# A change to a kernel

A Trainium2 kernel in raw Bass. Each change is traced through the code before it is run; then its result is given, and at the end why.

## The inputs

The reference program's inputs, by name, type and shape:

~~~text
L0_attn_a_inputs_q: float32 [8, 512, 256]
L0_attn_a_Wq: float32 [256, 256]
L0_attn_a_bq: float32 [256]
L0_attn_a_Wk: float32 [256, 256]
L0_attn_a_bk: float32 [256]
L0_attn_a_Wv: float32 [256, 256]
L0_attn_a_bv: float32 [256]
L0_attn_a_Wo: float32 [256, 256]
L0_attn_a_bo: float32 [256]
L0_attn_b_in_proj_w: float32 [1024, 256]
L0_attn_b_conv_w: float32 [512, 512, 4]
L0_attn_b_conv_b: float32 [512]
L0_attn_b_dt_w: float32 [512, 512]
L0_attn_b_dt_b: float32 [512]
L0_attn_b_A_log: float32 [512, 16]
L0_attn_b_D: float32 [512]
L0_attn_b_B_w: float32 [16, 512]
L0_attn_b_C_w: float32 [16, 512]
L0_attn_b_out_w: float32 [256, 512]
L0_ffn_Wr: float32 [256, 8]
L0_ffn_br: float32 [8]
L0_ffn_W1: float32 [8, 256, 512]
L0_ffn_b1: float32 [8, 512]
L0_ffn_W2: float32 [8, 512, 256]
L0_ffn_b2: float32 [8, 256]
~~~

## The kernel

This version passes the check below. Parts that the changes do not touch are left out, as marked.

~~~python
from contextlib import ExitStack
import concourse.bass as bass
from concourse import mybir
P = 128
BATCH, SEQ, D = 8, 512, 256
TOK = BATCH * SEQ
NCH = TOK // P
CPB = SEQ // P
KD = D // P
HEAD = 16
HPT = P // HEAD
E, HID = 8, 512
KH = HID // P
# ... lines 14 to 19 stand in the diff
F32R = mybir.dt.float32r
I32 = mybir.dt.int32
U32 = mybir.dt.uint32
ALU = mybir.AluOpType
ACT = mybir.ActivationFunctionType
AX = mybir.AxisListType
ds = bass.DynSlice
# ... lines 27 to 44 left out
AT_BANKS = ((6, 0, 3), (7, 3, 3), (1, 6, 2))
C_ID, C_TRI, C_ONE, C_BLK = 0, P, 2 * P, 3 * P
C_RST = 4 * P
C_THR = C_RST + E * NCH
# ... lines 49 to 55 stand in the diff
        def S(name):
            if name not in sems:
                sems[name] = ctx.enter_context(nc.semaphore(name))
# ... lines 59 to 68 stand in the diff
        blk = cst[:, C_BLK:C_BLK + P]
        heads = cst[:, C_BLK:C_BLK + P].rearrange("p (h m) -> p h m", h=HPT)[:, :, 0]
        tapw = sb("tapw", [P, TAPS, KD, DI])
        zw = sb("zw", [P, KD, DI])
        dtw = sb("dtw", [P, KI, DI])
        bcw = sb("bcw", [P, KI, 2 * NS])
        outw = sb("outw", [P, KI, D])
        a_neg = sb("a_neg", [P, KI, NS])
        mvec = sb("mvec", [P, 3, KI])
        far = sb("far", [P, KI * NS])
        far_sum = sb("far_sum", [P, 1])
        far_flag = sb("far_flag", [P, 1], I32)
        stack = sb("stack", [2 * 2 * NS, 2 * NS], F32R)
# ... lines 82 to 91 stand in the diff
                self.at = at
            def take(self, n):
                v = arena[:, self.at:self.at + n]
                self.at += n
                assert self.at <= AR, self.at
                return v
        fs = Space(0)
        w1 = fs.take(E * KD * HID).rearrange("p (e k h) -> p e k h", e=E, k=KD)
        w2 = fs.take(E * KH * D).rearrange("p (e k d) -> p e k d", e=E, k=KH)
        b2 = fs.take(E * D).rearrange("p (e d) -> p e d", e=E)
        FEED = fs.at
        s = Space(FEED)
        wqkv = s.take(KD * 3 * D).rearrange("p (k n) -> p k n", k=KD)
        wo = s.take(KD * D).rearrange("p (k n) -> p k n", k=KD)
        bkv = s.take(2 * D)
        bo = s.take(D)
        bq = s.take(KD)
        a_xn = s.take(CPB * D).rearrange("p (c d) -> p c d", c=CPB)
        a_xt = s.take(KD * SEQ).rearrange("p (k t) -> p k t", k=KD)
        a_eq = s.take(KD * SEQ).rearrange("p (k t) -> p k t", k=KD)
        a_rq = s.take(KD * SEQ).rearrange("p (k t) -> p k t", k=KD)
        a_qf = s.take(KD * SEQ).rearrange("p (k t) -> p k t", k=KD)
        a_k = s.take(CPB * D).rearrange("p (c d) -> p c d", c=CPB)
        a_ek = s.take(CPB * D).rearrange("p (c d) -> p c d", c=CPB)
        a_v = s.take(CPB * KD * (P + 1)).rearrange("p (c k n) -> p c k n", c=CPB, k=KD)
        a_kv = s.take(KD * (P + HPT)).rearrange("p (k n) -> p k n", k=KD)
# ... lines 118 to 127 stand in the diff
        r_mx, r_se, r_m2, r_pf = [s.take(NCH) for _ in range(4)]
        r_tl, r_te, r_ba = [s.take(E) for _ in range(3)]
        assert s.at <= AR - KI * (DI + D)
# ... lines 131 to 137 stand in the diff
        t_y = [s.take(D) for _ in range(2)]
        s = Space(AR - KI * (DI + D))
        cw = s.take(KI * DI).rearrange("p (k n) -> p k n", k=KI)
        ipw = s.take(KI * D).rearrange("p (k n) -> p k n", k=KI)
        s = Space(0)
        m_u, m_dt, m_sz = [[s.take(KI * SEQ).rearrange("p (k t) -> p k t", k=KI) for _ in range(2)]
                           for _ in range(3)]
        m_w = s.take(KI * SEQ).rearrange("p (k t) -> p k t", k=KI)
        m_xn = s.take(CPB * D).rearrange("p (c d) -> p c d", c=CPB)
        m_xt = s.take(KD * (SEQ + PAD)).rearrange("p (k t) -> p k t", k=KD)
        m_a = [s.take(KI * SEQ).rearrange("p (k t) -> p k t", k=KI) for _ in range(2)]
        m_b = [s.take(KI * SEQ).rearrange("p (k t) -> p k t", k=KI) for _ in range(4)]
        m_q = s.take(KI * SEQ).rearrange("p (k t) -> p k t", k=KI)
        m_y = s.take(KI * SEQ).rearrange("p (k t) -> p k t", k=KI)
# ... lines 152 to 159 stand in the diff
        def load_ffn(eng, r):
            for e in range(E):
                eng.dma_start(w1[:, e], T["W1"][e].rearrange("(k p) h -> p k h", p=P)).then_inc(S(f"ld_ffn{r}"), 16)
                eng.dma_start(w2[:, e], T["W2"][e].rearrange("(k p) d -> p k d", p=P)).then_inc(S(f"ld_ffn{r}"), 16)
            eng.dma_start(b2, T["b2"].partition_broadcast(P)).then_inc(S(f"ld_ffn{r}"), 16)
        LD_FFN = 16 * (2 * E + 1)
        @block.sync
        def _(sp):
            xin = T["x"].rearrange("b (c p) d -> p b c d", p=P)
            for b in range(BATCH):
                if b == 1:
                    sp.dma_start(cst[:, :], T["cst"]).then_inc(S("ld_cst"), 16)
                sp.dma_start(x[:, b * CPB:(b + 1) * CPB, :], xin[:, b]).then_inc(S(f"ld_x{min(b, 1)}"), 16)
            sp.wait_ge(S("ld_x1"), 16 * (BATCH - 1))
            load_ffn(sp, 0)
            sp.wait_ge(S("a_xupd"), BATCH)
            sp.wait_ge(S("xs_zeroed"), 16)
            sp.dma_start(ipw, T["ip_x"].rearrange("(k p) d -> p k d", p=P)).then_inc(S("ld_ipw"), 16)
            for k in range(TAPS):
                if k:
                    sp.wait_ge(S("tap_mm"), KD * k)
                sp.dma_start(cw, T["conv"][k].rearrange("(k p) d -> p k d", p=P)).then_inc(S(f"ld_cw{k}"), 16)
# ... lines 182 to 219 stand in the diff
                xv = x[:, ds(CPB * b, CPB) if not isinstance(b, int) else slice(CPB * b, CPB * b + CPB), :]
                g.tensor_tensor(xv, xv, bo.unsqueeze(1).to_broadcast([P, CPB, D]), ALU.add).then_inc(S("a_bias"), 1)
            g.wait_ge(S("ld_a"), 16 * 7)
            a_bias(0)
            with g.Fori(1, BATCH) as b:
                a_bias(b)
            def scatter(r):
                g.wait_ge(S(f"f{r}_pos"), 1)
                if r == 0:
# ... lines 229 to 258 stand in the diff
            def pairs(b):
                for p in range(NS // 2):
                    n = 2 * p
                    for st in (n, n + 1):
                        if st in POOL_C:
                            g.wait_ge(S("m_scan"), NS * b + st + 1)
                            g.wait_ge(S("m_cs"), NPC * b + pool_c(st) + 1)
                            g.tensor_tensor(m_b[st % 4], m_b[st % 4], m_c[pool_c(st) % 2].unsqueeze(1).to_broadcast([P, KI, SEQ]),
                                            ALU.mult).then_inc(S("m_cp"), 1)
                    g.wait_ge(S("m_c"), NVC * b + n + 2 - pool_c(n + 2))
                    g.wait_ge(S("m_cp"), NPC * b + pool_c(n + 2))
                    g.wait_ge(S("m_nsum"), (NS // 2) * b + p)
                    g.tensor_tensor(m_q, m_b[n % 4], m_b[(n + 1) % 4], ALU.add).then_inc(S("m_q"), 1)
            pairs(0)
# ... lines 273 to 280 stand in the diff
            a.dma_start(wqkv[:, :, D:2 * D], T["Wk"].rearrange("(k p) n -> p k n", p=P)).then_inc(S("ld_a"), 16)
            a.dma_start(wqkv[:, :, 2 * D:3 * D], T["Wv"].rearrange("(k p) n -> p k n", p=P)).then_inc(S("ld_a"), 16)
            a.dma_start(wo, T["Wo"].rearrange("(k p) n -> p k n", p=P)).then_inc(S("ld_a"), 16)
            a.dma_start(bkv, T["bkv"].partition_broadcast(P)).then_inc(S("ld_a"), 16)
            a.dma_start(bo, T["bo"].partition_broadcast(P)).then_inc(S("ld_a"), 16)
            a.dma_start(bq, T["bq"]).then_inc(S("ld_a"), 16)
            a.dma_start(wr[:, :, :], T["Wr"].rearrange("(k p) e -> p k e", p=P)).then_inc(S("ld_r"), 16)
            a.dma_start(br[:, :], T["br"].partition_broadcast(P)).then_inc(S("ld_r"), 16)
            a.dma_start(b1t[:, :, :], T["b1"]).then_inc(S("ld_r"), 16)
            a.wait_ge(S("ld_x1"), 16 * (BATCH - 1))
            for dst, name in ((zw, "zw"), (dtw, "dtw"), (bcw, "bcw"), (outw, "outw")):
                a.dma_start(dst[:, :, :], T[name].rearrange("(k p) n -> p k n", p=P)).then_inc(S("ld_m"), 16)
            a.dma_start(a_neg[:, :, :], T["A_log"]).then_inc(S("ld_m"), 16)
            a.dma_start(mvec[:, :, :], T["mvec"]).then_inc(S("ld_m"), 16)
            def xt_copy(b):
                a.wait_ge(S("a_tr"), b + 1)
                if not (isinstance(b, int) and b == 0):
# ... lines 298 to 301 left out
            def attention(b, before, more):
                a.wait_ge(S("a_q"), b + 1)
                if not (isinstance(b, int) and b == 0):
                    a.wait_ge(S("a_qf"), b)
                for k in range(KD):
                    a.activation(a_eq[:, k, :], ps[2 + k][:, :], ACT.Exp, bias=bq[:, k:k + 1])
                    last = a.activation(a_rq[:, k, :], ps[2 + k][:, :], ACT.Relu, bias=bq[:, k:k + 1])
# ... lines 309 to 312 left out
                if not (isinstance(b, int) and b == 0):
                    a.wait_ge(S("a_kf"), b)
                a.activation(a_ek, a_k, ACT.Exp).then_inc(S("a_ek"), 1)
                if more:
# ... lines 317 to 331 left out
            def feed(r):
                for b in range(BATCH):
                    a.wait_ge(S(f"f{r}_tr"), b + 1)
# ... lines 335 to 338 left out
                    last.then_inc(S(f"f{r}_xt"), 1)
# ... lines 340 to 352 left out
                def xt(par, n):
                    a.wait_ge(S(f"f{r}_tr{par}"), n + 1)
                    a.wait_ge(S(f"f{r}_h{par}"), n)
                    a.activation(t_xt[par], ps[par][:, 0:KD * P].rearrange("p (k t) -> p k t", k=KD), ACT.Copy)\
                        .then_inc(S(f"f{r}_xt{par}"), 1)
                def relu(e, par, n):
                    a.wait_ge(S(f"f{r}_ht{par}"), n + 1)
                    a.wait_ge(S(f"f{r}_ymm{par}"), n)
                    for k in range(KH):
                        last = a.activation(t_ht[par][:, k, :], ps[4 + par][:, k * P:(k + 1) * P], ACT.Relu,
                                            bias=b1t[:, row(e), k:k + 1].rearrange("p a b -> p (a b)"))
# ... lines 364 to 367 left out
                H = TILES // 2
# ... lines 369 to 371 left out
                def turn(i, more):
                    relu(expert(2 * i), 0, i)
                    xt(0, i + 1)
                    relu(expert(2 * i + 1), 1, i)
                    if more:
                        xt(1, i + 1)
# ... lines 378 to 383 left out
            def m_xtcopy(n):
                a.wait_ge(S("m_tr"), n + 1)
# ... lines 386 to 405 left out
            def m_sigmoid(n, par):
                a.wait_ge(S("m_th"), KI * n + KI)
                a.activation(m_dt[par], m_dt[par], ACT.Copy, bias=0.5, scale=0.5).then_inc(S("m_dt0"), 1)
# ... lines 409 to 421 left out
            def m_scan(b, par, more):
                def decays(st):
                    n = NS * b + st
                    if not (isinstance(b, int) and n < 2):
# ... lines 426 to 431 left out
                for st in range(NS):
# ... lines 433 to 437 left out
                    a.activation(m_b[st % 4], m_b[st % 4], ACT.Copy, bias=1e-6).then_inc(S("m_eps"), 1)
                    if st in POOL_C:
                        a.wait_ge(S("m_cb"), n + 1)
                        i = pool_c(st)
                        if not (isinstance(b, int) and NPC * b + i < 2):
                            a.wait_ge(S("m_cp"), NPC * b + i - 1)
                        a.activation(m_c[i % 2], ps[3][:, :], ACT.Copy).then_inc(S("m_cs"), 1)
                    if st == 0:
                        m_zevac(b, par, KI - 1)
# ... lines 447 to 453 stand in the diff
            m_scan(0, 0, True)
            with a.Fori(0, (BATCH - 2) // 2) as i:
                m_scan(2 * i + 1, 1, True)
                m_scan(2 * i + 2, 0, True)
# ... lines 458 to 460 left out
        def _(v):
            chain = S("v_chain")
            count = [0]
            def link(ins):
                count[0] += 1
                ins.then_inc(chain, 1)
                v.wait_ge(chain, count[0])
            def row_stats(c):
                return v.bn_stats(out=stats[:, row(c), :].rearrange("p a s -> p (a s)"),
                                  in_=x[:, row(c), :].rearrange("p a d -> p (a d)"))
            def layer_norm_scales(lo=0, hi=NCH):
                me, m2e, mo, m2o = [stats[:, lo:hi, i] for i in (1, 2, 4, 5)]
                d, q, var, t = [w[:, lo:hi] for w in nw]
                v.tensor_tensor(d, me, mo, ALU.subtract)
                v.tensor_tensor(q, me, mo, ALU.add)
                link(v.tensor_tensor(t, m2e, m2o, ALU.add))
                v.tensor_scalar(mean[:, lo:hi], q, 0.5, None, ALU.mult)
                link(v.tensor_scalar(var, t, 1.0 / D, LN_EPS, ALU.mult, ALU.add))
                link(v.tensor_tensor(q, d, d, ALU.mult))
                link(v.scalar_tensor_tensor(out=d, in0=q, scalar=0.25, in1=var, op0=ALU.mult, op1=ALU.add))
                y = rstd[:, lo:hi]
                link(v.tensor_scalar(y.bitcast(I32), d.bitcast(I32), -0.5, 1597463007.0, ALU.mult, ALU.add))
                for _ in range(4):
                    link(v.tensor_tensor(q, y, y, ALU.mult))
                    link(v.scalar_tensor_tensor(out=t, in0=q, scalar=-0.5, in1=d, op0=ALU.mult, op1=ALU.mult))
                    link(v.scalar_tensor_tensor(out=y, in0=t, scalar=1.5, in1=y, op0=ALU.add, op1=ALU.mult))
            def ln_apply(out, c):
                return v.tensor_scalar(out, x[:, row(c), :].rearrange("p a d -> p (a d)"), mean[:, row(c)],
                                       rstd[:, row(c)], ALU.subtract, ALU.mult)
            def first_stats(lo, hi):
                for c in range(lo, hi):
                    last = row_stats(c)
                link(last)
                layer_norm_scales(lo, hi)
# ... lines 495 to 500 left out
            def a_kvbias(b):
                if not (isinstance(b, int) and b == 0):
                    v.wait_ge(S("a_kvmm"), b)
                for c in range(CPB):
# ... lines 505 to 507 left out
                    v.tensor_tensor(a_k[:, c, :], ps[4 + c % 2][:, 0:D], bkv[:, 0:D], ALU.add).then_inc(S("a_kb"), 1)
# ... lines 509 to 514 left out
            def a_normalise(b):
# ... lines 516 to 524 left out
                v.reciprocal(a_nr, a_nr).then_inc(S("a_nrec"), 1)
# ... lines 526 to 539 left out
            def a_mask(b):
                v.wait_ge(S("a_kvmm"), b + 1)
                for k in range(KD):
                    g = ps[4][:, k * (P + 1):(k + 1) * (P + 1)]
                    v.tensor_tensor(a_kv[:, k, 0:P], g[:, 0:P], blk, ALU.mult)
                    last = v.tensor_scalar(a_kv[:, k, P:P + HPT], heads, g[:, P:P + 1], None, ALU.mult)
                last.then_inc(S("a_mask"), 1)
            def a_update(b):
                v.wait_ge(S("a_ymm"), b + 1)
                v.wait_ge(S("a_bias"), b + 1)
                for h in range(2):
                    c = CPB * b + 2 * h
                    xv = x[:, ds(c, 2) if not isinstance(b, int) else slice(c, c + 2), :]
                    last = v.tensor_tensor(xv, ps[6 + h][:, :].rearrange("p (c d) -> p c d", c=2), xv, ALU.add)
                last.then_inc(S("a_xadd"), 1)
                v.wait_ge(S("a_xadd"), b + 1)
                for c in range(CPB):
                    last = row_stats(CPB * b + c)
                last.then_inc(S("a_xupd"), 1)
            def attention(b, before, more):
                if more:
# ... lines 561 to 570 left out
            first_stats(0, CPB)
            a_norm(0)
            v.wait_ge(S("ld_x1"), 16 * (BATCH - 1))
            first_stats(CPB, NCH)
            v.wait_ge(S("ld_a"), 16 * 7)
            v.wait_ge(S("ld_cst"), 16)
            v.wait_ge(S("a_vone"), 1)
            attention(0, False, True)
            with v.Fori(1, BATCH - 1) as b:
                attention(b, True, True)
            attention(BATCH - 1, True, False)
            a_normalise(BATCH - 1)
            a_update(BATCH - 1)
            v.wait_ge(S("xs_zeroed"), 16)
# ... lines 585 to 594 stand in the diff
                tot, cum = r_tot.rearrange(ec, e=E), r_cum.rearrange(ec, e=E)
                v.wait_ge(S("ld_r"), 16 * 3)
                v.wait_ge(S(f"f{r}_lgmm"), BATCH)
                v_log = ps[7][:, 0:NCH * E].rearrange(ce, e=E)
                link(v.tensor_tensor(lg, v_log, br[:, :].unsqueeze(1).to_broadcast([P, NCH, E]), ALU.add))
                link(v.tensor_reduce(r_mx, lg, AX.X, ALU.max))
                top = r_mx.unsqueeze(2).to_broadcast([P, NCH, E])
                link(v.tensor_tensor(eq, lg, top, ALU.is_equal))
                v.tensor_tensor(lg, lg, top, ALU.subtract).then_inc(S(f"f{r}_lg"), 1)
                link(v.tensor_tensor(eq, eq, cst[:, C_DESC:C_DESC + E].unsqueeze(1).to_broadcast([P, NCH, E]), ALU.mult))
                link(v.tensor_reduce(r_m2, eq, AX.X, ALU.max))
                v.tensor_tensor(oh, eq, r_m2.unsqueeze(2).to_broadcast([P, NCH, E]), ALU.is_equal)\
# ... lines 607 to 613 stand in the diff
                                          op0=ALU.mult, op1=ALU.add))
                link(v.tensor_tensor(r_cmp.rearrange(ec, e=E), cum[:, :, NCH - 1:NCH].to_broadcast([P, E, NCH]),
                                     cst[:, C_THR:C_THR + NCH].unsqueeze(1).to_broadcast([P, E, NCH]), ALU.is_gt))
                link(v.tensor_reduce(r_tl, r_cmp.rearrange(ec, e=E), AX.X, ALU.add))
                link(v.tensor_tensor_scan(out=r_te, data0=ones[:, 0:E], data1=r_tl, initial=0.0,
                                          op0=ALU.mult, op1=ALU.add))
                v.tensor_tensor(r_ba, r_te, r_tl, ALU.subtract)
                link(v.tensor_tensor(cum, cum, tot, ALU.subtract))
                link(v.tensor_scalar(r_ba, r_ba, float(P), -1.0, ALU.mult, ALU.add))
                link(v.tensor_tensor(cum, cum, r_ba.unsqueeze(2).to_broadcast([P, E, NCH]), ALU.add))
                link(v.tensor_tensor(pm, ps[5][:, 0:NCH * E].rearrange(ce, e=E), r_cum.rearrange("p (e c) -> p c e", e=E),
                                     ALU.add))
                link(v.tensor_tensor(pm, pm, oh, ALU.mult))
                link(v.tensor_reduce(r_pf, pm, AX.X, ALU.add))
                v.tensor_copy(pos[:, :], r_pf)
                c2 = r_cmp2.rearrange("p (j e) -> p j e", e=E)
                link(v.tensor_tensor(c2, cst[:, C_IOTA:C_IOTA + 40].unsqueeze(2).to_broadcast([P, 40, E]),
                                     r_te.unsqueeze(1).to_broadcast([P, 40, E]), ALU.is_ge))
                link(v.tensor_reduce(r_te40, c2, AX.X, ALU.add))
                v.tensor_scalar(tile_e[:, :], r_te40, float(E - 1), None, ALU.min).then_inc(S(f"f{r}_pos"), 1)
                def hid(par, n):
# ... lines 635 to 685 stand in the diff
                v.wait_ge(S("m_dt1"), n + 1)
                v.tensor_tensor(m_w, m_dt[par], m_u[par], ALU.mult).then_inc(S("m_w"), 1)
            def m_bclo(n, par):
                v.wait_ge(S("m_bchi"), n + 1)
                v.tensor_tensor(m_bc[par][2 * NS:4 * NS, :], ps[0][0:2 * NS, :], m_bc[par][0:2 * NS, :].bitcast(F32),
                                ALU.subtract).then_inc(S("m_bclo"), 1)
            def m_gate(n, par, o):
                v.wait_ge(S("m_zth"), KI * n + o + 1)
                v.scalar_tensor_tensor(out=m_sz[par][:, o, :], in0=m_sz[par][:, o, :], scalar=1.0,
                                       in1=ps[Z_BANK[o]][:, :], op0=ALU.add, op1=ALU.mult).then_inc(S("m_sz"), 1)
            def m_final(b, par):
                v.wait_ge(S("m_nsum"), (NS // 2) * (b + 1))
                v.wait_ge(S("m_sz"), KI * (b + 1))
                for k in range(KI):
                    last = v.scalar_tensor_tensor(out=m_y[:, k, :], in0=m_u[par][:, k, :], scalar=mvec[:, 2, k:k + 1],
                                                  in1=ps[4 + k][:, :], op0=ALU.mult, op1=ALU.add)
                last.then_inc(S("m_y0"), 1)
                v.wait_ge(S("m_y0"), b + 1)
                v.scalar_tensor_tensor(out=m_y, in0=m_y, scalar=0.5, in1=m_sz[par], op0=ALU.mult, op1=ALU.mult)\
                    .then_inc(S("m_y"), 1)
            def m_update(b, h):
                v.wait_ge(S("m_omm"), 2 * b + h + 1)
                c = CPB * b + 2 * h
                xv = x[:, ds(c, 2) if not isinstance(c, int) else slice(c, c + 2), :]
                v.tensor_tensor(xv, ps[h][:, :].rearrange("p (c d) -> p c d", c=2), xv, ALU.add)\
# ... lines 711 to 714 left out
                for c in range(CPB):
                    last = row_stats(CPB * b + c)
                last.then_inc(S("m_stat"), 1)
            def m_db(b, par, st):
# ... lines 719 to 722 left out
                elif not (isinstance(b, int) and b == 0):
# ... lines 724 to 726 left out
            def m_scan(b, par, before, more, clip):
                def scan(st):
# ... lines 729 to 734 left out
                    v.tensor_tensor_scan(out=bt, data0=m_a[st % 2].rearrange("p k t -> p (k t)"), data1=bt,
                                         initial=0.0, op0=ALU.mult, op1=ALU.add).then_inc(S("m_scan"), 1)
# ... lines 737 to 740 left out
                def c_product(st):
# ... lines 742 to 744 left out
                    v.tensor_tensor(m_b[st % 4], m_b[st % 4], ps[3][:, :].unsqueeze(1).to_broadcast([P, KI, SEQ]),
                                    ALU.mult).then_inc(S("m_c"), 1)
                def others(st):
                    if st == 0:
                        if more:
                            m_norm(b + 1)
# ... lines 751 to 755 left out
                    if more and st == NS - 2:
                        m_dtw(b + 1, 1 - par)
                        m_bclo(b + 1, 1 - par)
                    if more and st in GATE_AT:
                        m_gate(b + 1, 1 - par, GATE_AT.index(st))
                for st in range(0, NS, 2):
# ... lines 762 to 771 left out
                    elif more:
# ... lines 773 to 776 left out
            def m_all(clip):
                m_scan(0, 0, False, True, clip)
                with v.Fori(0, (BATCH - 2) // 2) as i:
# ... lines 780 to 786 stand in the diff
            m_bclo(0, 0)
            m_gate(0, 0, 2)
            v.wait_ge(S("m_w"), 1)
# ... lines 790 to 800 left out
        def _(t):
            def turned(bank, src, k, n):
                return t.transpose(bank, src[:, k * P:(k + 1) * P], ident)
            def a_turn(b):
                t.wait_ge(S("a_xn"), b + 1)
                if not (isinstance(b, int) and b == 0):
                    t.wait_ge(S("a_xt"), b)
                for k in range(KD):
                    for c in range(CPB):
                        last = turned(ps[k][:, c * P:(c + 1) * P], a_xn[:, c, :], k, c)
# ... lines 811 to 818 left out
            def a_keyvalue(b):
                for c in range(CPB):
                    if c >= 2:
                        t.wait_ge(S("a_kb"), CPB * b + c - 1)
                    for k in range(KD):
                        last = t.matmul(ps[4 + c % 2][:, :], a_xt[:, k, c * P:(c + 1) * P], wqkv[:, k, D:3 * D],
                                        start=(k == 0), stop=(k == KD - 1))
                    last.then_inc(S("a_kvp"), 1)
            def a_attend(b):
# ... lines 828 to 831 left out
                for bank, u0, n in AT_BANKS:
                    for u in range(u0, u0 + n):
                        c, k = u // KD, u % KD
                        at = (u - u0) * (P + HPT)
# ... lines 836 to 852 left out
            def a_out(b):
                t.wait_ge(S("a_ot"), b + 1)
                for c in range(CPB):
                    for k in range(KD):
                        last = t.matmul(ps[6 + c // 2][:, (c % 2) * D:(c % 2) * D + D], a_ot[:, k, c * P:(c + 1) * P],
                                        wo[:, k, :], start=(k == 0), stop=(k == KD - 1))
                last.then_inc(S("a_ymm"), 1)
            def attention(b, before, more):
# ... lines 861 to 867 left out
                if more:
                    a_turn(b + 1)
                a_kvmm(b)
            t.wait_ge(S("ld_cst"), 16)
# ... lines 872 to 875 left out
            with t.Fori(1, BATCH - 1) as b:
# ... lines 877 to 881 left out
            def feed(r):
# ... lines 883 to 887 left out
                for b in range(BATCH):
                    t.wait_ge(S(f"f{r}_xn"), b + 1)
                    if b >= 2:
# ... lines 891 to 897 stand in the diff
                logits(r, BATCH - 1)
                t.wait_ge(S(f"f{r}_oh"), 1)
                t.matmul(ps[5][:, 0:NCH * E], tri, r_oh, start=True, stop=True)
                t.matmul(ps[6][:, 0:NCH * E], ones, r_oh, start=True, stop=True).then_inc(S(f"f{r}_rank"), 1)
                if r == 0:
                    t.wait_ge(S("ld_ipw"), 16)
                    for k in range(TAPS):
                        t.wait_ge(S(f"ld_cw{k}"), 16)
                        for d in range(KD):
# ... lines 907 to 909 left out
                            for c in range(KI):
                                last = t.matmul(ps[n % 2][:, :], ipw[:, c, d * P:(d + 1) * P], cw[:, c, :],
                                                start=(c == 0), stop=(c == KI - 1))
# ... lines 913 to 922 stand in the diff
                                        min_val=0, max_val=E - 1)
                def first(j, par, n):
                    e = expert(j)
                    t.wait_ge(S(f"f{r}_xt{par}"), n + 1)
# ... lines 927 to 932 left out
                def turn_hidden(par, n):
                    t.wait_ge(S(f"f{r}_hc{par}"), n + 1)
                    t.wait_ge(S(f"f{r}_relu{par}"), n)
                    for k in range(KH):
                        last = turned(ps[4 + par][:, k * P:(k + 1) * P], t_h[par], k, 0)
                    last.then_inc(S(f"f{r}_ht{par}"), 1)
                def second(j, par, n):
                    e = expert(j)
                    t.wait_ge(S(f"f{r}_relu{par}"), n + 1)
                    t.wait_ge(S(f"f{r}_y{par}"), n)
                    for k in range(KH):
                        last = t.matmul(ps[6 + par][:, 0:D], t_ht[par][:, k, :],
                                        w2[:, row(e), k, :].rearrange("p a h -> p (a h)"),
                                        start=(k == 0), stop=(k == KH - 1))
                    last.then_inc(S(f"f{r}_ymm{par}"), 1)
                H = TILES // 2
# ... lines 949 to 953 left out
                def turn(i, more):
                    turn_hidden(0, i)
                    first(2 * i + 1, 1, i)
                    tr(0, i + 1)
                    second(2 * i, 0, i)
                    turn_hidden(1, i)
                    first(2 * i + 2, 0, i + 1)
                    if more:
                        tr(1, i + 1)
                    second(2 * i + 1, 1, i)
# ... lines 964 to 969 left out
            def logits(r, b):
                t.wait_ge(S(f"f{r}_xt"), b + 1)
# ... lines 972 to 978 left out
            def m_turn(n):
                t.wait_ge(S("m_xn"), n + 1)
# ... lines 981 to 984 left out
                last.then_inc(S("m_tr"), 1)
# ... lines 986 to 1071 left out
            def m_scan(b, par, before, more):
                m_par[0] = 1 - par
                for q in range(2 * NS):
# ... lines 1075 to 1092 left out
                    if more:
                        m_pre(b + 1, q)
                    if more and q == 2 * NS - 1:
                        spread_b(b + 1, 1 - par, 1)
            t.wait_ge(S("m_far"), 1)
            t.matmul(ps[7][:, 0:1], ones, far_sum[:, :], start=True, stop=True).then_inc(S("m_farsum"), 1)
# ... lines 1099 to 1105 left out
            with t.Fori(0, (BATCH - 2) // 2) as i:
# ... lines 1107 to 1113 left out
def kernel(**inputs):
    import numpy as np
# ... lines 1116 to 1118 left out
    def a(name):
        return np.asarray(inputs[name])
    def cols(v):
        return v.reshape(-1, P).T
    cst = np.zeros((P, C_ALL), np.float32)
    i = np.arange(P)
    cst[:, C_ID:C_ID + P] = i[:, None] == i
    cst[:, C_TRI:C_TRI + P] = i[:, None] <= i
    cst[:, C_ONE:C_ONE + P] = 1
    cst[:, C_BLK:C_BLK + P] = i[:, None] // HEAD == i // HEAD
    cst[:, C_RST:C_RST + E * NCH] = np.arange(E * NCH) % NCH != 0
# ... lines 1130 to 1135 stand in the diff
        "cst": cst,
        "x": a("L0_attn_a_inputs_q"),
        "Wq": a("L0_attn_a_Wq"), "Wk": a("L0_attn_a_Wk"), "Wv": a("L0_attn_a_Wv"), "Wo": a("L0_attn_a_Wo"),
        "bq": cols(a("L0_attn_a_bq")),
        "bkv": np.concatenate([a("L0_attn_a_bk"), a("L0_attn_a_bv")]),
# ... lines 1141 to 1145 left out
        "zw": a(B + "in_proj_w")[DI:2 * DI].T,
        "conv": a(B + "conv_w").transpose(2, 1, 0),
        "dtw": a(B + "dt_w").T,
        "bcw": np.concatenate([a(B + "B_w"), a(B + "C_w")]).T,
        "outw": a(B + "out_w").T,
        "A_log": a(B + "A_log").reshape(KI, P, NS).transpose(1, 0, 2),
        "mvec": np.stack([cols(a(B + "conv_b")), cols(a(B + "dt_b")), cols(a(B + "D"))], 1),
    }
    nc = bacc.Bacc("TRN2", target_bir_lowering=False, num_devices=1)
    T, feed = {}, {}
    for name, v in arrays.items():
        v = np.ascontiguousarray(v)
        feed[f"in_{name}"] = v
        T[name] = nc.dram_tensor(f"in_{name}", v.shape, mb.dt.from_np(v.dtype), kind="ExternalInput").ap()
    T["out"] = nc.dram_tensor("out_x", (BATCH, SEQ, D), mb.dt.float32, kind="ExternalOutput").ap()
    build(nc, T)
    r = run(nc, [feed], core_ids=[0])
    return r.results[0]["out_x"]
~~~

## The check

Each version is built for the chip and then run in the instruction-level simulator with its race detector on. The run must end, and the outputs must be finite and agree with the reference within bounds. A version can fail by a data race, a semaphore race, a deadlock, NaN or inf, wrong values, a read of memory that it has not written, or a refusal by the build. The simulator fills memory that was never written with NaN and refuses most reads of bytes that still belong to an earlier tile.

## Change 1, to the kernel above

~~~diff
--- before.py
+++ after.py
@@ -14,6 +14,7 @@
 DI, NS, TAPS = 512, 16, 4
 KI = DI // P
 TILES = NCH + E - 1
+TURNS = TILES // 2
 PAD = TAPS - 1
 LN_EPS, NORM_EPS = 1e-5, 1e-6
 F32 = mybir.dt.float32
@@ -49,7 +50,10 @@
 C_DESC = C_THR + NCH
 C_IOTA = C_DESC + E
 C_STK = C_IOTA + 40
-C_ALL = C_STK + 32
+C_TOK = C_STK + 32
+C_ALL = C_TOK + NCH
+X_MEAN, X_RSTD, X_PMAX, X_TOK = D, D + 1, D + 2, D + 3
+XW = D + 4
 def build(nc, T):
     with ExitStack() as ctx:
         sems = {}
@@ -59,10 +63,11 @@
             return sems[name]
         def sb(name, shape, dt=F32):
             return ctx.enter_context(nc.sbuf_tensor(name, shape, dt))
-        x = sb("x", [P, NCH, D])
+        x_all = sb("x", [P, NCH, XW])
+        x = x_all[:, :, 0:D]
+        mean, rstd, pmax = [x_all[:, :, i] for i in (X_MEAN, X_RSTD, X_PMAX)]
         cst = sb("cst", [P, C_ALL])
         stats = sb("stats", [P, NCH, 6])
-        mean, rstd = sb("mean", [P, NCH]), sb("rstd", [P, NCH])
         nw = [sb(f"nw{i}", [P, NCH]) for i in range(4)]
         ident = cst[:, C_ID:C_ID + P]
         tri, ones = cst[:, C_TRI:C_TRI + P], cst[:, C_ONE:C_ONE + P]
@@ -82,10 +87,9 @@
         wr = sb("wr", [P, KD, E])
         br = sb("br", [P, E])
         b1t = sb("b1t", [P, E, KH])
-        pmax = sb("pmax", [P, NCH])
         pos = sb("pos", [P, NCH], U32)
         tile_e = sb("tile_e", [P, 40], I32)
-        AR = 34000
+        AR = 33900
         arena = sb("arena", [P, AR])
         class Space:
             def __init__(self, at):
@@ -118,10 +122,9 @@
         a_nr = s.take(CPB * KD * HPT)
         a_o = s.take(CPB * D).rearrange("p (c d) -> p c d", c=CPB)
         a_ot = s.take(KD * SEQ).rearrange("p (k t) -> p k t", k=KD)
-        zeros = s.take(D)
+        pad = s.take(XW)
         s = Space(FEED)
-        f_xn = s.take(NCH * D).rearrange("p (c d) -> p c d", c=NCH)
-        f_gather = f_xn
+        f_xn = [s.take(CPB * D).rearrange("p (c d) -> p c d", c=CPB) for _ in range(2)]
         tail = s.at
         f_xt = [s.take(KD * SEQ).rearrange("p (k t) -> p k t", k=KD) for _ in range(2)]
         r_lg, r_eq, r_ex, r_oh, r_pm, r_tot, r_cum, r_cmp = [s.take(NCH * E) for _ in range(8)]
@@ -131,7 +134,8 @@
         s = Space(tail)
         r_cmp2, r_te40 = s.take(40 * E), s.take(40)
         s = Space(tail)
-        t_x = [s.take(D) for _ in range(2)]
+        t_x = [s.take(XW) for _ in range(4)]
+        t_n = [s.take(D) for _ in range(2)]
         t_xt = [s.take(KD * P).rearrange("p (k t) -> p k t", k=KD) for _ in range(2)]
         t_h = [s.take(HID) for _ in range(2)]
         t_ht = [s.take(HID).rearrange("p (k t) -> p k t", k=KH) for _ in range(2)]
@@ -152,8 +156,8 @@
         m_c = [s.take(SEQ) for _ in range(2)]
         m_bc = [sb(f"m_bc{i}", [4 * NS, SEQ], F32R) for i in range(2)]
         ps = [ctx.enter_context(nc.psum_tensor(f"ps{i}", [P, 512], F32)) for i in range(8)]
-        xs = nc.dram_tensor("sorted_rows", (TILES * P, D), F32, kind="Internal").ap()
-        ys = [nc.dram_tensor(f"sorted_results{r}", (TILES * P, D), F32, kind="Internal").ap() for r in range(2)]
+        xs = nc.dram_tensor("sorted_rows", (TILES * P, XW), F32, kind="Internal").ap()
+        x_mid = nc.dram_tensor("residual", (TOK + 1, D), F32, kind="Internal").ap()
         block = ctx.enter_context(nc.Block())
         def row(c):
             return ds(c, 1) if not isinstance(c, int) else slice(c, c + 1)
@@ -182,38 +186,47 @@
             def tiles_loop(r):
                 def at(j):
                     return xs[j * P:(j + 1) * P] if isinstance(j, int) else xs[ds(j * P, P)]
-                def load(j, par):
-                    sp.dma_start(t_x[par], at(j)).then_inc(S(f"f{r}_x{par}"), 16)
-                H = TILES // 2
+                def load(k, kpar, par):
+                    j = 2 * k + par
+                    if not (isinstance(k, int) and k < 2):
+                        sp.wait_ge(S(f"f{r}_st{par}"), 16 * (k - 1))
+                    sp.dma_start(t_x[2 * kpar + par], at(j)).then_inc(S(f"f{r}_x{2 * kpar + par}"), 16)
                 sp.wait_ge(S(f"f{r}_scat"), 16 * NCH)
-                load(0, 0)
-                load(1, 1)
-                def turn(i, more):
-                    sp.wait_ge(S(f"f{r}_tr0"), i + 1)
-                    load(2 * i + 2, 0)
-                    if more:
-                        sp.wait_ge(S(f"f{r}_tr1"), i + 1)
-                        load(2 * i + 3, 1)
-                turn(0, True)
-                with sp.Fori(1, H - 1) as i:
-                    turn(i, True)
-                turn(H - 1, False)
+                for k in (0, 1):
+                    load(k, k, 0)
+                    load(k, k, 1)
+                with sp.Fori(1, (TURNS - 1) // 2) as i:
+                    for kpar in range(2):
+                        load(2 * i + kpar, kpar, 0)
+                        load(2 * i + kpar, kpar, 1)
+                load(TURNS - 1, 0, 0)
+                load(TURNS - 1, 0, 1)
+                load(TURNS, 1, 0)
             tiles_loop(0)
+            sp.wait_ge(S("f0_st0"), 16 * (TURNS + 1))
+            sp.wait_ge(S("f0_st1"), 16 * TURNS)
+            for b in range(BATCH):
+                sp.dma_start(x[:, b * CPB:(b + 1) * CPB, :],
+                             x_mid[b * SEQ:(b + 1) * SEQ].rearrange("(c p) d -> p c d", p=P))\
+                    .then_inc(S(f"ld_mid{min(b, 1)}"), 16)
             sp.wait_ge(S("m_xupd"), 2 * BATCH)
             load_ffn(sp, 1)
             tiles_loop(1)
-            out = T["out"].rearrange("b (c p) d -> p b c d", p=P)
-            for b in range(BATCH):
-                sp.wait_ge(S("f1_xupd"), b + 1)
-                sp.dma_start(out[:, b], x[:, b * CPB:(b + 1) * CPB, :]).then_inc(S("out_done"), 16)
-            sp.wait_ge(S("out_done"), 16 * BATCH)
+            sp.wait_ge(S("f1_st0"), 16 * (TURNS + 1))
+            sp.wait_ge(S("f1_st1"), 16 * TURNS)
         @block.gpsimd
         def _(g):
             g.memset(a_v[:, :, :, P:P + 1], 1.0).then_inc(S("a_vone"), 1)
-            g.memset(zeros, 0.0).then_inc(S("zero"), 1)
+            g.memset(pad, 0.0).then_inc(S("zero"), 1)
             g.wait_ge(S("zero"), 1)
+            g.wait_ge(S("ld_cst"), 16)
+            g.tensor_copy(x_all[:, :, X_TOK:X_TOK + 1].bitcast(U32), cst[:, C_TOK:C_TOK + NCH].unsqueeze(2))\
+                .then_inc(S("tok"), 1)
+            g.tensor_scalar(pad[:, X_TOK:X_TOK + 1].bitcast(U32), pad[:, X_TOK:X_TOK + 1], float(TOK), None, ALU.add)\
+                .then_inc(S("tok"), 1)
+            g.wait_ge(S("tok"), 2)
             g.wait_ge(S("ld_x1"), 16 * (BATCH - 1))
-            g.dma_start(xs.rearrange("(n p) d -> p n d", p=P), zeros.unsqueeze(1).to_broadcast([P, TILES, D]))\
+            g.dma_start(xs.rearrange("(n p) d -> p n d", p=P), pad.unsqueeze(1).to_broadcast([P, TILES, XW]))\
                 .then_inc(S("xs_zeroed"), 16)
             def a_bias(b):
                 g.wait_ge(S("a_xn"), b + 1)
@@ -229,30 +242,22 @@
                     g.wait_ge(S("xs_zeroed"), 16)
                 for c in range(NCH):
                     g.indirect_dma_start(out=xs, out_offset=bass.IndirectOffsetOnAxis(ap=pos[:, c:c + 1], axis=0),
-                                         in_=f_xn[:, c, :], in_offset=None).then_inc(S(f"f{r}_scat"), 16)
-            def store_tiles(r):
-                def store(j, par, n):
-                    g.wait_ge(S(f"f{r}_y{par}"), n)
-                    g.dma_start(ys[r][j * P:(j + 1) * P] if isinstance(j, int) else ys[r][ds(j * P, P)],
-                                t_y[par]).then_inc(S(f"f{r}_st{par}"), 16)
-                H = TILES // 2
-                store(0, 0, 1)
-                store(1, 1, 1)
-                with g.Fori(1, H) as i:
-                    store(2 * i, 0, i + 1)
-                    store(2 * i + 1, 1, i + 1)
-                store(TILES - 1, 0, H + 1)
-            def gather(r):
-                g.wait_ge(S(f"f{r}_st0"), 16 * (TILES - TILES // 2))
-                g.wait_ge(S(f"f{r}_st1"), 16 * (TILES // 2))
-                for c in range(NCH):
-                    g.indirect_dma_start(out=f_gather[:, c, :], out_offset=None, in_=ys[r],
-                                         in_offset=bass.IndirectOffsetOnAxis(ap=pos[:, c:c + 1], axis=0))\
-                        .then_inc(S(f"f_g{c // CPB}"), 16)
+                                         in_=x_all[:, c, :], in_offset=None).then_inc(S(f"f{r}_scat"), 16)
+            def send_tiles(r):
+                for j in range(TILES):
+                    k, par = j // 2, j % 2
+                    g.wait_ge(S(f"f{r}_y{par}"), k + 1)
+                    place = bass.IndirectOffsetOnAxis(ap=t_x[j % 4][:, X_TOK:X_TOK + 1].bitcast(U32), axis=0)
+                    if r == 0:
+                        sent = g.indirect_dma_start(out=x_mid, out_offset=place, in_=t_y[par], in_offset=None)
+                    else:
+                        sent = g.indirect_dma_start(out=T["out"].rearrange("b s d -> (b s) d"), out_offset=place,
+                                                    in_=t_y[par], in_offset=None, bounds_check=TOK - 1,
+                                                    oob_is_err=False)
+                    sent.then_inc(S(f"f{r}_st{par}"), 16)
             scatter(0)
-            store_tiles(0)
-            gather(0)
-            g.wait_ge(S("f0_xupd"), BATCH)
+            send_tiles(0)
+            g.wait_ge(S("m_stat0"), 1)
             for a in m_a:
                 g.memset(a[:, :, 0:1], 0.0).then_inc(S("m_zero"), 1)
             g.memset(m_xt[:, :, 0:PAD], 0.0).then_inc(S("m_zero"), 1)
@@ -273,8 +278,7 @@
             with g.Fori(1, BATCH) as b:
                 pairs(b)
             scatter(1)
-            store_tiles(1)
-            gather(1)
+            send_tiles(1)
         @block.scalar
         def _(a):
             a.dma_start(wqkv[:, :, 0:D], T["Wq"].rearrange("(k p) n -> p k n", p=P)).then_inc(S("ld_a"), 16)
@@ -447,7 +451,7 @@
                     if more:
                         m_pre(b + 1, 1 - par, st)
             a.wait_ge(S("m_zero"), 3)
-            a.wait_ge(S("f0_xupd"), BATCH)
+            a.wait_ge(S("m_stat0"), 1)
             a.wait_ge(S("m_aexp"), 3)
             for st in range(NS):
                 m_pre(0, 0, st)
@@ -585,10 +589,12 @@
             def feed(r, updated, n_updated):
                 v.wait_ge(S(updated), n_updated)
                 layer_norm_scales()
-                for c in range(NCH):
-                    last = ln_apply(f_xn[:, c, :], c)
-                    if c % CPB == CPB - 1:
-                        last.then_inc(S(f"f{r}_xn"), 1)
+                for b in range(BATCH):
+                    if b >= 2:
+                        v.wait_ge(S(f"f{r}_tr"), b - 1)
+                    for c in range(CPB):
+                        last = ln_apply(f_xn[b % 2][:, c, :], CPB * b + c)
+                    last.then_inc(S(f"f{r}_xn"), 1)
                 ce = "p (c e) -> p c e"
                 lg, eq, ex, oh, pm, cmp_ = [q.rearrange(ce, e=E) for q in (r_lg, r_eq, r_ex, r_oh, r_pm, r_cmp)]
                 ec = "p (e c) -> p e c"
@@ -607,7 +613,8 @@
                     .then_inc(S(f"f{r}_oh"), 1)
                 v.wait_ge(S(f"f{r}_ex"), 1)
                 link(v.tensor_reduce(r_se, ex, AX.X, ALU.add))
-                link(v.reciprocal(pmax[:, :], r_se))
+                link(v.reciprocal(r_mx, r_se))
+                link(v.tensor_copy(pmax, r_mx))
                 v.wait_ge(S(f"f{r}_rank"), 1)
                 link(v.tensor_copy(tot, ps[6][:, 0:NCH * E].rearrange("p (c e) -> p e c", e=E)))
                 link(v.tensor_tensor_scan(out=r_cum, data0=cst[:, C_RST:C_RST + E * NCH], data1=r_tot, initial=0.0,
@@ -635,51 +642,70 @@
                     v.wait_ge(S(f"f{r}_h{par}"), n + 1)
                     v.wait_ge(S(f"f{r}_ht{par}"), n)
                     v.tensor_copy(t_h[par], ps[2 + par][:, :]).then_inc(S(f"f{r}_hc{par}"), 1)
-                def res(j, par, n):
+                def norm(k, n, kpar, par):
+                    tx = t_x[2 * kpar + par]
+                    v.wait_ge(S(f"f{r}_x{2 * kpar + par}"), 16 * (n + 1))
+                    if not (isinstance(k, int) and k == 0):
+                        v.wait_ge(S(f"f{r}_tr{par}"), k)
+                    v.tensor_scalar(t_n[par], tx[:, 0:D], tx[:, X_MEAN:X_MEAN + 1], tx[:, X_RSTD:X_RSTD + 1],
+                                    ALU.subtract, ALU.mult).then_inc(S(f"f{r}_n{par}"), 1)
+                def bias(k, par):
+                    j = 2 * k + par
                     e = v.value_load(tile_e[0:1, ds(j, 1)] if not isinstance(j, int) else tile_e[0:1, j:j + 1],
                                      min_val=0, max_val=E - 1)
-                    v.wait_ge(S(f"f{r}_ymm{par}"), n + 1)
-                    v.wait_ge(S(f"f{r}_st{par}"), 16 * n)
+                    v.wait_ge(S(f"f{r}_ymm{par}"), k + 1)
+                    if not (isinstance(k, int) and k == 0):
+                        v.wait_ge(S(f"f{r}_st{par}"), 16 * k)
                     v.tensor_tensor(t_y[par], ps[6 + par][:, 0:D], b2[:, row(e), :].rearrange("p a d -> p (a d)"), ALU.add)\
-                        .then_inc(S(f"f{r}_y{par}"), 1)
-                H = TILES // 2
+                        .then_inc(S(f"f{r}_yb{par}"), 1)
+                def result(k, kpar, par):
+                    tx = t_x[2 * kpar + par]
+                    v.wait_ge(S(f"f{r}_yb{par}"), k + 1)
+                    v.scalar_tensor_tensor(out=t_y[par], in0=t_y[par], scalar=tx[:, X_PMAX:X_PMAX + 1], in1=tx[:, 0:D],
+                                           op0=ALU.mult, op1=ALU.add).then_inc(S(f"f{r}_y{par}"), 1)
                 v.wait_ge(S(f"ld_ffn{r}"), LD_FFN)
                 v.wait_ge(S(f"f{r}_pos"), 1)
+                norm(0, 0, 0, 0)
+                norm(0, 0, 0, 1)
                 hid(0, 0)
-                def turn(i):
-                    hid(1, i)
-                    res(2 * i, 0, i)
-                    hid(0, i + 1)
-                    res(2 * i + 1, 1, i)
-                turn(0)
-                with v.Fori(1, H) as i:
-                    turn(i)
-                res(TILES - 1, 0, H)
-                for b in range(BATCH):
-                    v.wait_ge(S(f"f_g{b}"), 16 * CPB * (r + 1))
-                    for c in range(CPB * b, CPB * b + CPB):
-                        last = v.scalar_tensor_tensor(out=x[:, c, :], in0=f_gather[:, c, :], scalar=pmax[:, c:c + 1],
-                                                      in1=x[:, c, :], op0=ALU.mult, op1=ALU.add)
-                    if r == 0:
-                        link(last)
-                        for c in range(CPB * b, CPB * b + CPB):
-                            last = row_stats(c)
-                    last.then_inc(S(f"f{r}_xupd"), 1)
+                def turn(k, n, kpar):
+                    norm(k + 1, n, 1 - kpar, 0)
+                    hid(1, k)
+                    bias(k, 0)
+                    if not (isinstance(k, int) and k == TURNS - 1):
+                        norm(k + 1, n, 1 - kpar, 1)
+                    result(k, kpar, 0)
+                    hid(0, k + 1)
+                    bias(k, 1)
+                    result(k, kpar, 1)
+                turn(0, 0, 0)
+                with v.Fori(1, (TURNS - 1) // 2) as i:
+                    turn(2 * i - 1, i, 1)
+                    turn(2 * i, i, 0)
+                turn(TURNS - 2, (TURNS - 1) // 2, 1)
+                turn(TURNS - 1, (TURNS - 1) // 2, 0)
+                bias(TURNS, 0)
+                result(TURNS, 1, 0)
             feed(0, "a_xupd", BATCH)
-            v.wait_ge(S("f0_xupd"), BATCH)
-            v.wait_ge(S("m_zero"), 3)
+            v.wait_ge(S("ld_mid0"), 16)
+            for c in range(CPB):
+                last = row_stats(c)
+            link(last)
+            layer_norm_scales(0, CPB)
             v.tensor_copy(stack[:, :], cst[0:4 * NS, C_STK:C_STK + 2 * NS]).then_inc(S("m_stack"), 1)
-            layer_norm_scales()
+            v.tensor_copy(nw[0][:, 0:1], ones[:, 0:1]).then_inc(S("m_stat0"), 1)
+            def m_norm(n):
+                if not (isinstance(n, int) and n == 0):
+                    v.wait_ge(S("m_tr"), n)
+                for c in range(CPB):
+                    last = ln_apply(m_xn[:, c, :], CPB * n + c)
+                last.then_inc(S("m_xn"), 1)
+            m_norm(0)
             v.wait_ge(S("m_aexp"), 3)
             link(v.tensor_scalar(far[:, :], a_neg[:, :, :].rearrange("p k s -> p (k s)"), -5.0, None, ALU.is_lt))
             v.tensor_reduce(far_sum[:, :], far[:, :], AX.X, ALU.add).then_inc(S("m_far"), 1)
             v.wait_ge(S("m_farsum"), 1)
             link(v.tensor_copy(far_flag[:, :], ps[7][:, 0:1]))
-            def m_norm(n):
-                v.wait_ge(S("m_tr"), n)
-                for c in range(CPB):
-                    last = ln_apply(m_xn[:, c, :], CPB * n + c)
-                last.then_inc(S("m_xn"), 1)
             def m_dtw(n, par):
                 v.wait_ge(S("m_dt0"), n + 1)
                 v.tensor_scalar(m_dt[par], m_dt[par], 1e-4, 1.0, ALU.max, ALU.min).then_inc(S("m_dt1"), 1)
@@ -780,7 +806,9 @@
                     m_scan(2 * i + 1, 1, True, True, clip)
                     m_scan(2 * i + 2, 0, True, True, clip)
                 m_scan(BATCH - 1, 1, True, False, clip)
-            m_norm(0)
+            v.wait_ge(S("m_zero"), 3)
+            v.wait_ge(S("ld_mid1"), 16 * (BATCH - 1))
+            first_stats(CPB, NCH)
             m_gate(0, 0, 0)
             m_gate(0, 0, 1)
             m_dtw(0, 0)
@@ -891,7 +919,7 @@
                         t.wait_ge(S(f"f{r}_xt"), b - 1)
                     for k in range(KD):
                         for c in range(CPB):
-                            last = turned(ps[2 * (b % 2) + k][:, c * P:(c + 1) * P], f_xn[:, CPB * b + c, :], k, c)
+                            last = turned(ps[2 * (b % 2) + k][:, c * P:(c + 1) * P], f_xn[b % 2][:, c, :], k, c)
                     last.then_inc(S(f"f{r}_tr"), 1)
                     if b:
                         logits(r, b - 1)
@@ -913,10 +941,11 @@
                             last.then_inc(S("tap_mm"), 1)
                     t.wait_ge(S("tapw"), TAPS * KD)
                 def tr(par, n):
-                    t.wait_ge(S(f"f{r}_x{par}"), 16 * (n + 1))
-                    t.wait_ge(S(f"f{r}_xt{par}"), n)
+                    t.wait_ge(S(f"f{r}_n{par}"), n + 1)
+                    if not (isinstance(n, int) and n == 0):
+                        t.wait_ge(S(f"f{r}_xt{par}"), n)
                     for k in range(KD):
-                        last = turned(ps[par][:, k * P:(k + 1) * P], t_x[par], k, 0)
+                        last = turned(ps[par][:, k * P:(k + 1) * P], t_n[par], k, 0)
                     last.then_inc(S(f"f{r}_tr{par}"), 1)
                 def expert(j):
                     return t.value_load(tile_e[0:1, ds(j, 1)] if not isinstance(j, int) else tile_e[0:1, j:j + 1],
@@ -1130,6 +1159,7 @@
     cst[:, C_THR:C_THR + NCH] = np.arange(NCH) * P
     cst[:, C_DESC:C_DESC + E] = E - np.arange(E)
     cst[:, C_IOTA:C_IOTA + 40] = np.arange(40)
+    cst[:, C_TOK:C_TOK + NCH] = np.arange(NCH) * P + i[:, None]
     cst[:, C_STK:C_STK + 32] = i[:, None] % 32 == np.arange(32)
     B = "L0_attn_b_"
     arrays = {
~~~

### Trace

1. The diff in order.
- Constants: TURNS = 39 // 2 = 19, C_TOK, XW = 260.
- `x_all` [P, 32, 260] holds x, mean, rstd, pmax and a token id.
- AR becomes 33900; `pad` replaces `zeros`; `f_xn` becomes two batch buffers; there are four `t_x` and two `t_n`.
- `xs` gets 260 columns; `x_mid` (4097 rows) replaces `ys`.
- sync: `tiles_loop` loads four slots, `x` is reloaded from `x_mid`, and the output stores go.
- gpsimd: writes token ids and pad, scatters from `x_all`, and `send_tiles` scatters by token id.
- scalar: waits on `m_stat0`.
- vector: batched feed, `norm`/`bias`/`result`, and an earlier `m_norm(0)`.
- tensor: reads `t_n`, waits on `f{r}_n{par}`.
- host: the C_TOK table.

2. Space. `x` grows by 512 bytes a partition, three [P,32] tensors go (-384), `cst` grows by 128 and the arena shrinks by 400: net -144. Attention use is 18432 + 13662 = 32094 words. Mamba use is 33798 words, below 33900. `pad` at 31834..32094 lies under `cw`, which starts at 30828; sync waits for `xs_zeroed` before `ipw` and `cw`, so the pad DMA has read it by then.

3. Operands. `x[:, row(c), :].rearrange("p a d -> p (a d)")` now has a row step of 260, but a is 1; `w1`-style slices merge a size-1 axis in the same form. `mean[:, row(c)]` is a [P,1] scalar. The id copy and pad add run on gpsimd in SBUF. `pad` starts at 0.0, so its id becomes 4096. Ids move only by DMA without a cast, so their bits survive. Are they ready before the scatter? `g.wait_ge(S("tok"), 2)` comes first.

4. Feed. `f_xn[b % 2]` at b=2 waits `f{r}_tr` >= 1, the transposes of b=0; at b=7 it waits for 6, those of b=5. The PE reads the same parity. `pmax` is written through `link` before the `_pos` increment, and mean and rstd earlier, so the scatter sees a complete row.

5. Loads. Trips k=0,1 need no wait. The loop gives i=1..8, k=2..17; then 18 and tile 38 (k=19, par 0). Slot 2*kpar+par was last used by k-2; the wait `16 * (k - 1)` asks for sends 0..k-2. Could two sends share `st{par}` in flight and fill that count early? Send k needs `y{par}` >= k+1, and `bias(k, par)` waits for `16 * k`, so each parity has one in flight.

6. Vector trips. turn(0,0,0) calls norm(1,0,1,0): x2 >= 16. turn(1,1,1) calls norm(2,1,0,0): x0 >= 32. turn(2,1,0) calls norm(3,1,1,0): x2 >= 32. A middle trip i=5 runs turns 9 and 10, with norms 10 and 11 at 16*6. turn(18,9,0) calls norm(19,9,1,0): x2 >= 160, matching its ten loads (k=1,3,..19). Does `norm(k + 1, ..)` block on something later? It needs tr0 >= k+1, and PE's tr(0, k) comes in its turn k-1, before `first` of tile 2k; its load needs st0 of k-1, whose result vector has already issued. `t_y` is updated after `yb` and read by the send after `y`. No cycle appears in printed lines; the PE prologue is left out.

7. Removed waits. The `f0_xupd` waits of gpsimd and scalar become `m_stat0`, which follows `ld_mid0`, and that follows both `st` totals (20 and 19 sends). Does `m_norm(0)` write `m_xn` (14336..15360) over `w2`? All round-0 matmuls precede those sends, so the order holds. Remaining rows are covered by `ld_mid1` at 16*7 before `first_stats(CPB, NCH)`. `nw[0]` is rewritten after a linked chain.

8. Row 4096 of `x_mid`. Every pad row of round 0 carries id 4096, so many elements name one row, and sends 36 and 37 (different parities) can be in flight together. That row is never read back: sync reads only up to BATCH*SEQ. The Trainium skill's DMA page says indices must be unique within one scatter and that a repeated row keeps one writer's data; here the loser does not matter for values. Whether the detector objects to it cannot be read from the lines.

9. Who fills `xs` in round 1? The only pad fill is `g.dma_start(xs.rearrange(..), pad..)`, once, with `xs_zeroed` awaited in `scatter` only at `if r == 0`. `scatter(1)` writes 4096 of the 4992 rows. The other 896 keep whatever they held: id 4096 where round 0 did not use the row, but a whole round-0 token row where it did. Was this harmless before? Then the result came back by gather at `pos`, so unused rows were never read. Now `send_tiles(1)` sends all 39 tiles by the id in each row.

10. Example. Say expert 0 has 520 tokens in round 0 and 505 in round 1. Round 0 fills rows 0..519, reserving 640; round 1 reserves 512 and rows 505..511 are pad, but hold round-0 tokens with ids below 4096. `bounds_check=TOK - 1` passes them. Those tokens also have their genuine rows. Each such token's `out` row is written twice: once from round 1's x, and once from the x before the first expert layer and the Mamba block, with stale mean, rstd and pmax.

11. Does the genuine write always win? Tiles go out in j order. The stale row sits at the end of an expert's range; a token still with that expert has its genuine row earlier or in the same tile, so the stale one tends to land last. Nothing re-pads `xs`, and nothing filters ids by round. Identical counts per expert would leave none; x changes by a full expert layer and Mamba block, so equal counts in all eight experts are improbable.

12. Weighing. Loads, turns, space and handoffs close. The stale rows of step 9 should put finite but old results in some output rows, with double writes to `out` that parity semaphores do not order. A race report on those rows, or on row 4096, is the alternative; wrong values are the firmer expectation, since they hold whatever the order tracking does with indirect addresses.

Verdict before the run: it gives wrong values (chance of passing: 8 in 100).

### Result

The version failed with a data race.

~~~text
RaceCondition: Single-core race (core 0)
WRITE(residual) without proper synchronization with prior op WRITE(residual) that updates f0_st0 to 240, but this WRITE only waited on f0_st0 >= 224. Both are SDMA packets (numbered per (queue, engine) ring, over the whole run, in the order their producers registered them): prior is packets on SWDGE queue 0 (qPoolDynamic) engines 8,9,10,11,12,13,14,15 (#61 on engine 0); current is packets on SWDGE queue 0 (qPoolDynamic) engines 9,10,11,12,13,14,15 (#62 on engine 0): the two DMAs spray these bytes over their engines differently (or the simulator does not know which engine moves which byte of on [cut]
Prior Instruction I-501 :  PL DMACopy out=[dt.float32@residual_set:[[256, 4097], [1, 256]]] in=[dt.float32@arena_set+24592:[[33900, 128], [1, 256]], dt.uint32@arena_set+20739:[[33900, 128], [1, 1]], R[Pool_last_index_499]] queue=qPoolDynamic mode=Copy oob_is_err=True cce_op=AluOpType.bypass single_packet=False ant_dge_precooked=False  update:S[f0_st0]+=16
Current Instruction I-505 :  PL DMACopy out=[dt.float32@residual_set:[[256, 4097], [1, 256]]] in=[dt.float32@arena_set+24848:[[33900, 128], [1, 256]], dt.uint32@arena_set+20999:[[33900, 128], [1, 1]], R[Pool_last_index_503]] queue=qPoolDynamic mode=Copy oob_is_err=True cce_op=AluOpType.bypass single_packet=False ant_dge_precooked=False  update:S[f0_st1]+=16
~~~

## Trying a fix

Step 8 found it: tiles 28 and 29 (`f0_st0` to 240, then `f0_st1`, waited only to 224) write `residual` row 4096; the spray clause is cut. Pads need dropping in both rounds. Steps 9 and 10 give the masked stale ids, so `xs` needs padding again.

~~~diff
--- before.py
+++ after.py
@@ -158,5 +158,5 @@
         ps = [ctx.enter_context(nc.psum_tensor(f"ps{i}", [P, 512], F32)) for i in range(8)]
         xs = nc.dram_tensor("sorted_rows", (TILES * P, XW), F32, kind="Internal").ap()
-        x_mid = nc.dram_tensor("residual", (TOK + 1, D), F32, kind="Internal").ap()
+        x_mid = nc.dram_tensor("residual", (TOK, D), F32, kind="Internal").ap()
         block = ctx.enter_context(nc.Block())
         def row(c):
@@ -239,6 +239,5 @@
             def scatter(r):
                 g.wait_ge(S(f"f{r}_pos"), 1)
-                if r == 0:
-                    g.wait_ge(S("xs_zeroed"), 16)
+                g.wait_ge(S("xs_zeroed"), 16 * (r + 1))
                 for c in range(NCH):
                     g.indirect_dma_start(out=xs, out_offset=bass.IndirectOffsetOnAxis(ap=pos[:, c:c + 1], axis=0),
@@ -249,10 +248,7 @@
                     g.wait_ge(S(f"f{r}_y{par}"), k + 1)
                     place = bass.IndirectOffsetOnAxis(ap=t_x[j % 4][:, X_TOK:X_TOK + 1].bitcast(U32), axis=0)
-                    if r == 0:
-                        sent = g.indirect_dma_start(out=x_mid, out_offset=place, in_=t_y[par], in_offset=None)
-                    else:
-                        sent = g.indirect_dma_start(out=T["out"].rearrange("b s d -> (b s) d"), out_offset=place,
-                                                    in_=t_y[par], in_offset=None, bounds_check=TOK - 1,
-                                                    oob_is_err=False)
+                    rows = x_mid if r == 0 else T["out"].rearrange("b s d -> (b s) d")
+                    sent = g.indirect_dma_start(out=rows, out_offset=place, in_=t_y[par], in_offset=None,
+                                                bounds_check=TOK - 1, oob_is_err=False)
                     sent.then_inc(S(f"f{r}_st{par}"), 16)
             scatter(0)
@@ -278,4 +274,12 @@
             with g.Fori(1, BATCH) as b:
                 pairs(b)
+            g.wait_ge(S("m_xupd"), 2 * BATCH)
+            g.memset(pad, 0.0).then_inc(S("zero"), 1)
+            g.wait_ge(S("zero"), 2)
+            g.tensor_scalar(pad[:, X_TOK:X_TOK + 1].bitcast(U32), pad[:, X_TOK:X_TOK + 1], float(TOK), None, ALU.add)\
+                .then_inc(S("tok"), 1)
+            g.wait_ge(S("tok"), 3)
+            g.dma_start(xs.rearrange("(n p) d -> p n d", p=P), pad.unsqueeze(1).to_broadcast([P, TILES, XW]))\
+                .then_inc(S("xs_zeroed"), 16)
             scatter(1)
             send_tiles(1)
~~~

Id 4096 exceeds `TOK - 1`, so pads reach neither target and the remaining ids are distinct. The second fill of `xs` follows all round-0 loads, and `scatter(1)` waits for 32. `pad` lies inside `m_y`, whose last readers likely precede `m_xupd` 16; the round-1 spaces printed end below it. No space is added. Risks are left-out users of that range, the simulator's handling of dropped rows, and a further fault in the change that the race hid. Chance of passing: 72 in 100.

The patched version passed the check.

The pass confirms that dropping id 4096 removes the reported race, and the whole patch was not run on a chip. It cures rather than quiets: no send writes a pad row. The second fill of `xs` was not tested alone; the stale rows rest on steps 9 and 10. Given up are the dummy row of `x_mid` and any overlap of that fill with the Mamba block, since it waits for `m_xupd`. That `m_y` is free by then rests partly on left-out lines.

## Why change 1 failed

The rule is the check's: two unordered writes to the same DRAM bytes are a data race. The Trainium skill's DMA page agrees that a later DMA's write is not ordered after an earlier DMA's write without a wait on the earlier one's completion, and that indices must be unique within one scatter. Before the change, `store_tiles` wrote `ys[r][j * P:(j + 1) * P]`, a separate block for each tile, so neighbouring stores needed no order. A chip would not be harmed by this pair, since sync reads only `x_mid[b * SEQ:(b + 1) * SEQ]`, never row 4096.

The trace in hindsight. Step 8 reached the place: "many elements name one row, and sends 36 and 37 (different parities) can be in flight together". It then set the matter aside because the row is never read and "whether the detector objects to it cannot be read from the lines". The stated check fails any data race, and harmless values do not exempt one. Following the waits from `send_tiles` through `bias` shows that two neighbouring sends such as those of tiles 28 and 29 (2k and 2k + 1) have no wait between them; they race where both hold pad rows.

Step 12 ranked wrong values as firmer, yet round 0's sends run long before round 1's results are compared, so the race is met first.

The stale rows of steps 9 to 11 follow from the printed code: `xs` is padded once and `scatter(1)` writes 4096 of 4992 rows. That outcome was not run. The patched version does not have it, because it fills `xs` with pad rows again before `scatter(1)`.

To carry over. When a change scatters padding rows to one dummy row, check whether separate scatters can write that row with no completion wait between them; an unread row is still a race to the checker.
